# A change to a kernel

A Trainium2 kernel in raw Bass. Each change is traced through the code before it is run; then its result is given, and at the end why.

## The inputs

From the reference program:

~~~python
kernel_name = 'mk_decoder_postln_d1_seqx_r4_60ae14'
~~~

The reference program's inputs, by name, type and shape:

~~~text
x: float32 [8, 512, 256]
ctx_1024: float32 [8, 1601, 256]
mask_Bx1x1xS2_bf1: bool [8, 1, 1, 1601]
L0_attn_Wq: float32 [256, 256]
L0_attn_bq: float32 [256]
L0_attn_Wk: float32 [256, 256]
L0_attn_Wv: float32 [256, 256]
L0_attn_bv: float32 [256]
L0_attn_Wo: float32 [256, 256]
L0_attn_bo: float32 [256]
L0_attn_lna_w: float32 [256]
L0_attn_lnc_w: float32 [16]
L0_attn_lnd_w: float32 [16]
L0_attn_Wlq: float32 [16, 16]
L0_attn_blq: float32 [16]
L0_attn_Wlk: float32 [16, 16]
L0_attn_blk: float32 [16]
L0_attn_Wlv: float32 [16, 16]
L0_attn_blv: float32 [16]
L0_attn_temp: float32 []
L0_attn_threshold: float32 []
L0_attn_factor: float32 []
L0_xattn_Wq: float32 [256, 256]
L0_xattn_Wk: float32 [256, 256]
L0_xattn_Wv: float32 [256, 256]
L0_xattn_Wo: float32 [256, 256]
L0_ffn_W_base: float32 [256, 256]
L0_ffn_b_base: float32 [256]
L0_ffn_W_enc: float32 [8, 256, 64]
L0_ffn_b_enc: float32 [8, 64]
L0_ffn_W_dec: float32 [8, 64, 256]
L0_ffn_b_dec: float32 [8, 256]
L0_ffn_W_down: float32 [8, 256, 64]
L0_ffn_b_down: float32 [8, 64]
L0_ffn_W_up: float32 [8, 64, 256]
L0_ffn_b_up: float32 [8, 256]
L0_ffn_connected_idx: int32 [8]
~~~

## The kernel

This version passes the check below. Parts that the changes do not touch are left out, as marked.

~~~python
from contextlib import ExitStack
import concourse.bass as bass
from concourse import mybir
F32 = mybir.dt.float32
BF16 = mybir.dt.bfloat16
U8 = mybir.dt.uint8
I32 = mybir.dt.int32
ALU = mybir.AluOpType
ACT = mybir.ActivationFunctionType
AX = mybir.AxisListType
P = 128
B, T, D = 8, 512, 256
H, HD = 16, 16
S2 = 1601
QT = T // P
CH = D // P
HC = P // HD
GH = 4
NG = HC // GH
ITERS = 3
TOK = B * HD
EPS = 1e-5
SRING, MRING = 2, 2
# ... lines 24 to 31 left out
R_MAX = (49, 48)
ROWS = (99, 113)
# ... lines 34 to 46 left out
    def __init__(self, first, order, end=()):
        self.first, self.order, self.end = first, Order(order), frozenset(end)
# ... lines 49 to 51 left out
        self.index = {n: i for i, n in enumerate(self.names)}
    def before(self, name):
        return self.index[name]
    def after(self, name):
        return self.index[name] + 1
def sbuf(nc, stack, name, shape, dt=F32):
    return stack.enter_context(nc.sbuf_tensor(name, shape, dt))
def program(nc, g):
    with ExitStack() as whole:
        g.sem = lambda name: whole.enter_context(nc.semaphore(name))
        banks = whole.enter_context(nc.psum_tensor("banks", [P, 6, T], F32))
        g.banks = banks
        g.mx = [banks[:, 4 + i, :] for i in range(2)]
        g.scores = [banks[:, i, :] for i in range(SRING)]
        g.max_scores = [banks[:, SRING + 2 * i:SRING + 2 * i + 2, :] for i in range(MRING)]
        g.av = whole.enter_context(nc.psum_tensor("values", [P, T], F32))
        g.W = whole.enter_context(nc.psum_tensor("work", [P, T], F32))
        g.ident = sbuf(nc, whole, "ident", [P, P])
        g.ident_b = sbuf(nc, whole, "ident_b", [P, P], BF16)
        g.mhalf = sbuf(nc, whole, "mhalf", [P, 2 * H])
        g.attn_dram = nc.dram_tensor("attn_dram", (B, HD, D), F32, kind="Internal").ap()
        g.part_dram = nc.dram_tensor("parts_dram", (CH, PARTS, P, T), BF16, kind="Internal").ap()
        g.kpart_dram = nc.dram_tensor("key_parts_dram", (CH, PARTS, P, S2), BF16, kind="Internal").ap()
        g.flat_dram = nc.dram_tensor("flat_dram", (2, SP_), BF16, kind="Internal").ap()
# ... lines 76 to 81 stand in the diff
COLUMNS = HC + TOK + 2 * CH
SP_ = XKT * P
PIECES = ((0, 401), (401, 400), (801, 400), (1201, 400))
NP = len(PIECES)
HP = HC // 2
WHOLE, REST = divmod(S2, T)
MAX_A_PAIR = QT * WHOLE + 1
MXG = GH // 2 * MAX_A_PAIR
MAX_A_SLOT = MXG // XKT
KBUF = 4
LEAD = 4
NE, EH, ER = 8, 64, 64
NPAIR = NE * EH // P
GROUPS = CH * NG
# ... lines 96 to 103 left out
def short_self_attention(nc, g, s, view, beside):
    ident, av, sem = g.ident, g.av, g.sem
    bank = [g.banks[:, i, :] for i in range(6)]
    def sb(name, shape, dt=F32):
        return sbuf(nc, s, name, shape, dt)
    x, xn, xnT = view["x"], view["xn"], view["xnT"]
    wq, wk, wv, wo = view["wq"], view["wk"], view["wv"], view["wo"]
# ... lines 111 to 119 left out
    head = colv[:, 0:HC]
# ... lines 121 to 134 left out
    stats = sb("s_stats", [TOK, 6])
    meanvar = sb("s_meanvar", [TOK, 2])
# ... lines 137 to 143 stand in the diff
    proj = view["proj"]
    rowt, qT, cq, kT, vT = view["rowt"], view["qT"], view["cq"], view["kT"], view["vT"]
    sqk, sqq, ksM, vbd, pr, pT = view["sqk"], view["sqq"], view["ksM"], view["vbd"], view["pr"], view["pT"]
# ... lines 147 to 204 left out
        for dst, src in ((x, g.x_head), (ident[:], g.c_ident), (rowv[:], g.rows.broadcast_to([TOK, ROW_VECTORS]))):
            sp.dma_start(dst, src).then_inc(early, 16)
        for dst, src in ((wq, g.WqT), (wk, g.WkT)):
# ... lines 208 to 320 left out
        def transposes(out, pieces):
            for i, src in enumerate(pieces):
                last = pe.transpose(out[:, i * TOK:(i + 1) * TOK], src, ident[:])
            return last
# ... lines 325 to 494 left out
        for row, i in ((BQ_CENTRED, 0), (BK_CENTRED, 1)):
            v.tensor_scalar(heads(row), bl[0:1, i, :].unsqueeze(1).broadcast_to([1, HC, HD]), bmean[0:1, i:i + 1], None,
                            ALU.subtract)
        for row, i in ((BK, 1), (BV, 2)):
# ... lines 499 to 617 left out
        v.tensor_copy(proj[:], bank[1][:, 0:D]).then_inc(proj_in, 2)
# ... lines 619 to 625 stand in the diff
        xqT, xkT, xvT, xoT, wbase = (sb(n, [P, CH, D]) for n in ("xqT", "xkT", "xvT", "xoT", "wbase"))
        wenc = sb("wenc", [P, CH, NE, EH])
        wdecT = sb("wdecT", [P, CH, NE * EH])
        gram = sb("gram", [P, NPAIR, P])
        wdb = sb("wdec_bdec", [P, NPAIR])
# ... lines 631 to 645 left out
        kst = sb("xk_stacks", [P, CH, HP, 2, SP_], BF16)
        qst = sb("xq_stacks", [P, CH, HP, 2, T], BF16)
# ... lines 648 to 658 stand in the diff
        qrest = sb("xq_rest", [P, T])
# ... lines 660 to 670 stand in the diff
        l8 = sb("l8", [P, NE])
# ... lines 672 to 674 left out
        stats = sb("xstats", [P, 2, QT, 6])
# ... lines 676 to 679 left out
        made = sem("x_made")
# ... lines 681 to 692 stand in the diff
                "mxd": sem(f"{stage}_max_made"),
                "mxr": sem(f"{stage}_max_read"),
                "comb_ready": sem(f"{stage}_max_parts"),
                "mrow_out": sem(f"{stage}_max_rows_out"),
                "max_in": sem(f"{stage}_max_in"),
                "w_full": sem(f"{stage}_work_full"),
                "w_free": sem(f"{stage}_work_free"),
# ... lines 700 to 715 left out
        front, loop = signals("front"), signals("loop")
        loop["mv_ready"]["x2"], loop["rstd_ready"]["x2"] = sem("x_meanvar_x2"), sem("x_rstd_x2")
        loop["normed"]["x2"] = sem("x_normed_x2")
# ... lines 719 to 732 stand in the diff
            (("kproj", 6, NEXT), 1), (("kproj", 7, NEXT), 1), (("v", 4, NEXT), 2), (("v", 5, NEXT), 2),
# ... lines 734 to 736 left out
        AT_END = [(job, part, parts) for job, parts in SLOT_END for part in range(parts)]
# ... lines 738 to 741 left out
        def norm_steps(step, what, first, last, rel):
            return [(step, what, q, rel) for q in range(first, last)]
# ... lines 744 to 754 stand in the diff
            50: norm_steps("apply", "y", 2, 4, PREV),
# ... lines 756 to 787 left out
        VECTOR_BESIDE = {"": {0: ("kproj", 0, 0)}, "queries": {1: ("kproj", 1, 0), 2: ("kproj", 3, 0)},
                         "scores": {1: ("kproj", 2, 0), 2: ("qproj rest", 0, 0)}}
# ... lines 790 to 797 stand in the diff
# ... lines 798 to 802 left out
                nc.tensor.wait_ge(on["w_free"], taken)
            elif not ph.first:
                nc.tensor.wait_ge(front["w_free"], len(FIRST.order.names))
        def transposes(W, src, c):
            for q in range(QT):
                last = nc.tensor.transpose(W[:, q * P:(q + 1) * P], src[:, q, c * P:(c + 1) * P], ident[:])
            return last
        def units(part, parts, n):
            return range(n * part // parts, n * (part + 1) // parts)
        def rows_of(W, lhs, rhs, half, these, extra=None):
            steps = CH + (extra is not None)
            for n in these:
                i, c = divmod(n, steps)
                q = 2 * half + i
                left, right = (lhs[:, c, q * P:(q + 1) * P], rhs[:, c, :]) if c < CH else (
                    extra[0][:, q * P:(q + 1) * P], extra[1][:])
                last = nc.tensor.matmul(W[:, i * D:(i + 1) * D], left, right, start=c == 0, stop=c == steps - 1)
            return last
        def pe_job(ph, job, part=0, parts=1):
# ... lines 822 to 825 left out
            W = g.W[:]
# ... lines 827 to 833 left out
            elif name in ("qproj rest", "qproj head"):
                if name == "qproj rest":
                    pe.wait_ge(rest_in, CH)
                else:
                    pe.wait_ge(on["w_free"], ph.order.after(("x1T head", 0, 0)))
                some = slice(P, T) if name == "qproj rest" else slice(0, P)
# ... lines 840 to 854 stand in the diff
                last = rows_of(W, x2T, wbase, i, units(part, parts, 2 * (CH + 1)), (midT, wup))
            elif name == "kproj":
                c, piece = divmod(i, NP)
# ... lines 858 to 894 left out
            elif name == "mid":
                if part == 0:
# ... lines 897 to 908 stand in the diff
                    last = pe.transpose(W[:, n * P:(n + 1) * P], wdec[:, n, i * P:(i + 1) * P], ident[:])
            elif name == "gw":
                if part == 0:
                    pe.wait_ge(on["w_free"], ph.order.after(("wdT", 1, 0)))
# ... lines 913 to 924 left out
        def pair_number(first, of, x):
            return MXG * of + x - (0 if first else MXG + AHEAD)
# ... lines 927 to 946 left out
        def pe_next_pair(of, x):
            n = pair_number(False, of, x)
            if x == 0 and of % NG == 0:
                nc.tensor.wait_ge(on["stacked"], 16 * NTOP * (of // NG))
# ... lines 951 to 956 stand in the diff
            k, gr = divmod(m % GROUPS, NG)
            if t == 0 and m and j == 0:
# ... lines 959 to 968 stand in the diff
            m, t = divmod(sl, XKT)
            b, kg = divmod(m, GROUPS)
            k, gr = divmod(kg, NG)
# ... lines 972 to 984 left out
        def pe_slot(m, t):
# ... lines 986 to 1007 stand in the diff
            act.wait_ge(on["w_full"], ph.order.after(job))
# ... lines 1009 to 1016 stand in the diff
                act.activation(hT[:, i, :], W[:], ACT.Relu, bias=benc[:, i:i + 1]).then_inc(on["w_free"], 1)
# ... lines 1018 to 1060 left out
        def act_later(ph, job):
# ... lines 1062 to 1067 left out
            elif name == "qproj":
                act.wait_ge(on["w_free"], ph.order.after(job))
                act.activation(qpart[:, 1, :], qrest[:], ACT.Copy).then_inc(on["qmid"], 1)
            elif name in ("qproj rest", "qproj head"):
# ... lines 1072 to 1102 stand in the diff
                nc.scalar.wait_ge(summed, sl - 1)
# ... lines 1104 to 1111 left out
            act_exp(m, t, 2)
# ... lines 1113 to 1123 stand in the diff
            ins.then_inc(own["dve"], 1)
        def dve_settle():
            nc.vector.wait_ge(own["dve"], links["dve"])
        def dve_link(ins):
            dve_mark(ins)
            dve_settle()
        def dve_step(ph, step):
# ... lines 1131 to 1148 left out
            elif name == "apply":
                if q == 0:
                    v.wait_ge(on["rstd_ready"][of], rstd_count(what, b))
                last = v.tensor_scalar(x[:, q, :], x[:, q, :], meanvar[:, n, q, 0:1], rstd[:, n, q:q + 1],
# ... lines 1153 to 1158 stand in the diff
            return max(b, 1) if what == "x1" else 2 * b + (1 if what == "x2" else 2)
# ... lines 1160 to 1184 left out
                v.tensor_copy(adp[:], sc[0:1, 2:3]).then_inc(adp_ready, 1)
# ... lines 1186 to 1192 stand in the diff
            W = g.W[:]
            W2 = W[:].rearrange("p (q d) -> p q d", q=2)
            if name == "kproj":
                n = PIECES[i % NP][1]
                use = 2 * NP * (b - 1 if b else 0) + i
# ... lines 1198 to 1221 left out
                v.tensor_tensor(x2[:, 2 * i:2 * i + 2, :], W2, x2[:, 2 * i:2 * i + 2, :], ALU.add).then_inc(on["w_free"], 1)
            elif name == "v":
# ... lines 1224 to 1230 left out
                else:
                    rows = S2 - tiles[0] * P
# ... lines 1233 to 1239 stand in the diff
                    v.tensor_tensor(lrows[:, 0, :].rearrange("p (n e) -> p n e", e=2),
# ... lines 1241 to 1245 left out
                    last.then_inc(lrows_ready, 1)
# ... lines 1247 to 1294 stand in the diff
            todo = pairs_at(m, t)
            parts = t == XKT - LEAD and m + 1 < B * GROUPS
            if parts:
                dve_max_parts(MAIN, m + 1, 0)
            if in_between(sl):
                dve_job(MAIN, in_between(sl))
# ... lines 1301 to 1308 stand in the diff
                dve_job(MAIN, ends_at(sl))
# ... lines 1310 to 1361 left out
        def sp_key_parts(i, use, these=(0, 1, 2)):
# ... lines 1363 to 1371 left out
        def sp_query_parts(i, use, some=slice(0, T), these=(0, 1, 2)):
# ... lines 1373 to 1377 left out
        def sp_key_stacks(b, c, top, some=slice(0, S2)):
# ... lines 1379 to 1384 left out
            if top and some.start == 0:
                for par in range(2):
                    row = R_MASK[par]
                    nc.sync.dma_start(kst[row:row + 1, c, :, par, :],
                                      g.mask_dram[b:b + 1].unsqueeze(1).broadcast_to([1, HP, SP_])).then_inc(on["stacked"], 16)
        def sp_query_stacks(c, top, some=slice(0, T), done=None):
            for j in range(TOP) if top else range(TOP, len(QPART)):
                src = g.part_dram[c, QPART[j]][:, some].rearrange("(h e d) n -> e d h n", e=2, d=HD)
                for par in range(2):
# ... lines 1394 to 1400 stand in the diff
            if b or c:
                before = GROUPS * b - (NG if c == 0 else 0)
                if before:
                    nc.sync.wait_ge(made, GH * XKT * before)
# ... lines 1405 to 1410 stand in the diff
                nc.sync.wait_ge(out_done, 16 * b)
            nc.sync.dma_start(x2[:], g.x1_dram[b].rearrange("(q p) d -> p q d", p=P)).then_inc(x1_in, 16)
# ... lines 1413 to 1424 left out
        def sp_store_out(b):
            nc.sync.wait_ge(on["normed"]["x2"], 2 * b + 2)
            nc.sync.dma_start(g.out[b].rearrange("(q p) d -> p q d", p=P), x2[:]).then_inc(out_done, 16)
        def sp_free_key_dram(b, c):
            nc.sync.wait_ge(on["stacked"], 16 * NTOP * (2 * (b - 1) + c))
# ... lines 1430 to 1462 stand in the diff
        def with_head(x):
# ... lines 1464 to 1576 left out
        def act_first(jobs):
            for n, job in enumerate(jobs):
                if n:
                    act_later(FIRST, jobs[n - 1])
                act_job(FIRST, job)
            act_first_later(jobs[-1:])
# ... lines 1583 to 1667 left out
        def spare(h2, par, n):
            return kst[:, 1, h2, par, 0:2 * n].bitcast(F32)
        squares = spare(1, 1, ITERS * D)
        states = [spare(0, 0, ITERS * D), spare(0, 1, ITERS * D)]
        view = {
# ... lines 1673 to 1679 stand in the diff
            "vT": [two(states[1][:, i * D:(i + 1) * D]) for i in range(ITERS)],
# ... lines 1681 to 1683 left out
                      for i in range(2)],
# ... lines 1685 to 1691 stand in the diff
        g.attn_out = sem("x_attention_out")
        own_self = s.enter_context(ExitStack())
        self_sp, self_pool, self_act, self_pe, self_dve = short_self_attention(nc, g, own_self, view, beside)
        def sp_front(sp):
# ... lines 1696 to 1703 left out
            sp.wait_ge(front["normed"]["x1"], 2)
            sp_store_x1(0)
            sp.wait_ge(g.attn_out, 16)
# ... lines 1707 to 1712 stand in the diff
            sp.wait_ge(front["qparts_out"], 144)
            sp.wait_ge(flat_in[1], N_FLAT)
            sp.wait_ge(front["stacked"], 16 * NTOP_FIRST)
# ... lines 1716 to 1718 left out
        def pool_front(pool):
# ... lines 1720 to 1723 left out
                pool_klow(i, 0)
# ... lines 1725 to 1736 stand in the diff
# ... lines 1737 to 1739 left out
        def dve_front(dve):
            self_dve(dve)
            v = nc.vector
            for n, (of, x) in enumerate(first_pairs):
# ... lines 1744 to 1748 left out
                if n == 5:
                    dve.wait_ge(kept, 1)
# ... lines 1751 to 1759 stand in the diff
# ... lines 1760 to 1783 left out
        t_oT_made, t_oT_in = sem("t_outputs_transposed"), [sem(f"t_outputs_transposed_in{c}") for c in range(CH)]
        t_xo_made, t_normed = sem("t_projected"), sem("t_normed")
# ... lines 1786 to 1788 left out
# ... lines 1789 to 1794 stand in the diff
        tail_mid = (g.W[:], g.banks[:, 4, :])
        tail_y = (g.banks[:, 2:4, 0:D], g.banks[:, 0:2, 0:D])
# ... lines 1797 to 1811 stand in the diff
# ... lines 1812 to 1848 left out
            for i in range(2):
                pe.wait_ge(t_mid_in, i + 1)
                for half in range(2):
                    q = 2 * i + half
                    one = pe.matmul(tail_y[i][:, half, :], midT[:, q * P:(q + 1) * P], wup[:],
                                    start=False, stop=True)
                one.then_inc(t_y_made, 1)
# ... lines 1856 to 1862 stand in the diff
            for i in range(NPAIR):
                act.wait_ge(t_enc_made, i + 1)
                a.activation(hT[:, i, :], tail_enc[i], ACT.Relu, bias=benc[:, i:i + 1]).then_inc(t_enc_in, 1)
# ... lines 1866 to 1869 left out
# ... lines 1870 to 1876 stand in the diff
                for q in range(2 * i, 2 * i + 2):
                    dve_mark(v.bn_stats(stats[:, 1, q, :], x2[:, q, :]))
            def normed(what):
                dve_step(MAIN, ("aggr", what, 0, last))
                dve.wait_ge(on["rstd_ready"]["x2"], rstd_count(what, last))
                for q in range(QT):
                    v.tensor_scalar(x2[:, q, :], x2[:, q, :], meanvar[:, 1, q, 0:1], rstd[:, 1, q:q + 1],
                                    ALU.subtract, ALU.mult).then_inc(t_normed, 1)
# ... lines 1885 to 1894 stand in the diff
            normed("x2")
# ... lines 1896 to 1972 left out
    head = np.arange(P)[:, None] // HD == np.arange(HC)[None]
# ... lines 1974 to 2019 left out
~~~

## The check

Each version is built for the chip and then run in the instruction-level simulator with its race detector on. The run must end, and the outputs must be finite and agree with the reference within bounds. A version can fail by a data race, a semaphore race, a deadlock, NaN or inf, wrong values, a read of memory that it has not written, or a refusal by the build. The simulator fills memory that was never written with NaN and refuses most reads of bytes that still belong to an earlier tile.

## Change 1, to the kernel above

~~~diff
--- before.py
+++ after.py
@@ -76,6 +76,7 @@
         g.mask_dram = nc.dram_tensor("mask_dram", (B, SP_), BF16, kind="Internal").ap()
         g.x1_dram = nc.dram_tensor("x1_dram", (B, T, D), F32, kind="Internal").ap()
         g.max_dram = nc.dram_tensor("max_dram", (2 * GH * QT, P), BF16, kind="Internal").ap()
+        g.rsum_dram = nc.dram_tensor("rsum_dram", (2, GH, T), F32, kind="Internal").ap()
         cross_attention_and_ffn(nc, g)
 XKT = -(-S2 // P)
 ROW_VECTORS = D + 5 * HD + ITERS + 2
@@ -137,7 +138,7 @@
     mx = sb("s_max", [TOK, H])
     rsum = sb("s_rsum", [TOK, H])
     outs = sb("s_outs", [TOK, ITERS, D])
-    adiff = sb("s_abs_diff", [TOK, D])
+    adiff = view["adiff"]
     asum = sb("s_abs_sum", [TOK, 1])
     ones = sb("s_ones", [P, P])
     diff, lim, keep, other = (sb(n, [P, 1]) for n in ("s_diff", "s_lim", "s_keep", "s_other"))
@@ -619,7 +620,6 @@
     return self_sp, self_pool, self_act, self_pe, self_dve
 def cross_attention_and_ffn(nc, g):
     sem, W, ident, ident_b, scores, pairs, av = g.sem, g.W, g.ident, g.ident_b, g.scores, g.max_scores, g.av
-    Wb = W[:].bitcast(BF16)
     with ExitStack() as s:
         def sb(name, shape, dt=F32):
             return sbuf(nc, s, name, shape, dt)
@@ -648,11 +648,13 @@
         vals = sb("xv_rows", [P, CH, XKT, HC, HD + 1])
         probs = sb("xprobs", [P, 2, GH, T])
         oS = sb("xo_unnormed", [P, T])
-        rz = sb("xrsum", [P, QT, GH])
-        nmp = sb("xneg_max_pieces", [P, 2, GH // 2, 2, QT, WHOLE + 1])
+        oT = sb("xo_by_dims", [P, CH, T])
+        rs = sb("xrsum", [P, 2, GH * T // P])
+        rz = sb("xrsum_last", [P, QT, GH])
+        nmp = sb("xneg_max_pieces", [P, 2, 2, GH // 2, QT, WHOLE + 1])
         nm = sb("xneg_max", [P, GH * QT])
-        comb = sb("xneg_max_parts", [P, 2, GH * QT], BF16)
-        mrow = sb("xneg_max_rows", [2 * GH * QT, P], BF16)
+        comb = sb("xneg_max_parts", [P, 2, 2, GH // 2 * QT], BF16)
+        mrow = sb("xneg_max_rows", [P, 2 * GH * QT], BF16)
         kpart = sb("xk_parts", [P, KBUF, PARTS, PIECES[0][1]], BF16)
         krest = sb("xk_rest", [P, KBUF, PIECES[0][1]])
         qpart = sb("xq_parts", [P, PARTS, T], BF16)
@@ -660,11 +662,11 @@
         xa = sb("xa", [P, QT, D])
         at = sb("attn_rows", [HD, D])
         xT = sb("xT", [P, CH, T])
-        ox = sb("ox", [P, QT, D])
         x2 = sb("x2", [P, QT, D])
         x2T = sb("x2T", [P, CH, T])
         hT = sb("hT", [P, NPAIR, T])
         err = sb("err", [P, 2, T])
+        rsb = err[:, 1, :]
         loss = sb("loss", [P, NPAIR])
         lrows = sb("loss_rows", [P, 1 + CH, NE])
         xsum = sb("x2_sums", [P, CH])
@@ -681,12 +683,18 @@
         exped = sem("x_exped")
         summed = sem("x_summed")
         evac = sem("x_values_out")
+        moved = sem("x_outputs_moved")
+        inverted = sem("x_sums_inverted")
+        rs_out = sem("x_inverses_out")
+        spread = sem("x_inverses_spread")
+        scaled = sem("x_outputs_scaled")
         x1_in = sem("x_x1_in")
         lrows_ready = sem("x_loss_rows")
         adp_ready = sem("x_adapter")
         adp_in = sem("x_adapter_in")
         out_done = sem("x_out")
         own = {e: sem(f"x_own_{e}") for e in ("dve", "pool")}
+        N_MOVED = 16 * (1 + GH)
         def signals(stage):
             x1 = {w: {"x1": sem(f"{stage}_{w}_x1")} for w in ("meanvar", "rstd", "normed")}
             return {
@@ -719,14 +727,12 @@
         on = dict(front)
         NOW, NEXT, PREV = 0, 1, -1
         IN_BETWEEN = {
-            1: ("otr", 3, PREV), 2: ("oT", 0, PREV), 4: ("oT", 1, PREV), 8: ("x1T", 0, NEXT), 10: ("max", 1, NOW),
-            11: ("x1T", 1, NEXT), 12: ("x2T", 0, PREV), 14: ("otr", 0, NOW), 16: ("x2T", 1, PREV), 18: ("v", 3, NOW),
-            23: ("max", 2, NOW), 27: ("otr", 1, NOW), 35: ("loss", 0, PREV), 36: ("max", 3, NOW),
-            41: ("otr", 2, NOW), 49: ("max", 0, NEXT),
+            8: ("x1T", 0, NEXT), 11: ("x1T", 1, NEXT), 14: ("x2T", 0, PREV), 16: ("x2T", 1, PREV), 18: ("v", 3, NOW),
+            35: ("loss", 0, PREV),
         }
         SLOT_END = [
-            (("kproj", 0, NEXT), 1), (("kproj", 1, NEXT), 1), (("v", 0, NOW), 2), (("xo", 0, PREV), 2),
-            (("xo", 1, PREV), 2), (("v", 1, NOW), 2), (("kproj", 2, NEXT), 1), (("kproj", 3, NEXT), 1),
+            (("kproj", 0, NEXT), 1), (("kproj", 1, NEXT), 1), (("v", 0, NOW), 2), (("v", 1, NOW), 2),
+            (("xo", 0, PREV), 2), (("xo", 1, PREV), 2), (("kproj", 2, NEXT), 1), (("kproj", 3, NEXT), 1),
             (("qproj", 0, NEXT), 2), (("v", 2, NOW), 2), (("enc", 0, PREV), 2), (("gram", 0, PREV), 2),
             (("enc", 1, PREV), 2), (("kproj", 4, NEXT), 1), (("gram", 1, PREV), 2), (("enc", 2, PREV), 2),
             (("gram", 2, PREV), 3), (("enc", 3, PREV), 2), (("gram", 3, PREV), 2), (("kproj", 5, NEXT), 1),
@@ -744,11 +750,15 @@
         def choose_steps(first, last):
             return [("choose", "adapter", n, PREV) for n in range(first, last)]
         VECTOR_WORK = {
+            1: [("invert", "o", 3, PREV)], 4: [("scale", "o", 3, PREV), ("aggr", "x1", 0, NEXT)],
+            14: [("invert", "o", 0, NOW)], 18: [("scale", "o", 0, NOW)],
+            27: [("invert", "o", 1, NOW)], 32: [("scale", "o", 1, NOW)],
+            40: [("invert", "o", 2, NOW)], 44: [("scale", "o", 2, NOW)],
             2: norm_steps("stats", "x1", 0, 2, NEXT), 3: norm_steps("stats", "x1", 2, 4, NEXT),
-            4: [("aggr", "x1", 0, NEXT)], 5: norm_steps("apply", "x1", 0, 2, NEXT),
-            6: norm_steps("apply", "x1", 2, 4, NEXT), 7: norm_steps("stats", "x2", 0, 2, PREV),
-            8: norm_steps("stats", "x2", 2, 4, PREV), 9: [("aggr", "x2", 0, PREV)],
-            10: norm_steps("apply", "x2", 0, 2, PREV), 11: norm_steps("apply", "x2", 2, 4, PREV),
+            5: norm_steps("apply", "x1", 0, 2, NEXT),
+            6: norm_steps("apply", "x1", 2, 4, NEXT), 8: norm_steps("stats", "x2", 0, 2, PREV),
+            9: norm_steps("stats", "x2", 2, 4, PREV), 10: [("aggr", "x2", 0, PREV)],
+            11: norm_steps("apply", "x2", 0, 2, PREV), 12: norm_steps("apply", "x2", 2, 4, PREV),
             35: choose_steps(0, 4), 36: choose_steps(4, 8), 37: choose_steps(8, CHOOSE_STEPS),
             45: norm_steps("stats", "y", 0, 2, PREV), 47: norm_steps("stats", "y", 2, 4, PREV),
             48: [("aggr", "y", 0, PREV)], 49: norm_steps("apply", "y", 0, 2, PREV),
@@ -790,8 +800,7 @@
         BESIDE = [("kproj", i, 0) for i in range(NP)] + [("qproj rest", 0, 0)]
         AFTER = [("x1T head", 0, 0), ("qproj head", 0, 0)]
         BETWEEN_TILES = {5: ("kproj", 4, 0), 8: ("kproj", 5, 0), 11: ("v", 4, 0), 14: ("kproj", 6, 0), 17: ("v", 5, 0),
-                         20: ("kproj", 7, 0), 22: ("v", 6, 0), 24: ("qproj", 1, 0), MXG + 1: ("max", 0, 0),
-                         MXG + 2: ("v", 7, 0), MXG + 4: ("v", 0, 0), MXG + 6: ("v", 1, 0)}
+                         20: ("kproj", 7, 0), 22: ("v", 6, 0), 24: ("qproj", 1, 0), MXG + 2: ("v", 7, 0), MXG + 4: ("v", 0, 0), MXG + 6: ("v", 1, 0)}
         FIRST = Phase(True, [*BESIDE, *AFTER, *BETWEEN_TILES.values()])
         last = B - 1
         MAIN = Phase(False, work_in_order())
@@ -840,15 +849,13 @@
                 for kin in range(CH):
                     last = pe.matmul(W[:, some], xqT[:, kin, i * P:(i + 1) * P], xT[:, kin, some],
                                      start=kin == 0, stop=kin == CH - 1)
-            elif name == "oT":
-                last = transposes(W, ox, i)
             elif name == "x2T":
                 pe.wait_ge(on["normed"]["x2"], 2 * b + 1)
                 last = transposes(W, x2, i)
             elif name == "xo":
                 if part == 0:
-                    pe.wait_ge(on["w_free"], ph.order.after(("oT", 1, b)))
-                last = rows_of(W, x2T, xoT, i, units(part, parts, 2 * CH))
+                    pe.wait_ge(scaled, GROUPS * (b + 1))
+                last = rows_of(W, oT, xoT, i, units(part, parts, 2 * CH))
             elif name == "y":
                 if part == 0:
                     pe.wait_ge(on["w_free"], ph.order.after(("mid", 0, b)))
@@ -897,12 +904,6 @@
                     pe.wait_ge(adp_in, 64 * (b + 1))
                 for kin in units(part, parts, CH):
                     last = pe.matmul(W[0:ER, :], wdown[:, kin, :], x2T[:, kin, :], start=kin == 0, stop=kin == CH - 1)
-            elif name == "max":
-                pe.wait_ge(on["comb_ready"], max(GROUPS * b + i, 1))
-                last = pe.transpose(Wb[0:2 * GH * QT, 0:P], comb[:].rearrange("p a b -> p (a b)"), ident_b[:])
-            elif name == "otr":
-                pe.wait_ge(evac, GROUPS * b + i + 1)
-                last = transposes(W, oS[:].rearrange("p (q n) -> p q n", q=QT), 0)
             elif name == "wdT":
                 pe.wait_ge(loaded, N_LOADS)
                 for n in units(part, parts, NPAIR):
@@ -951,6 +952,14 @@
             if n < MRING:
                 nc.tensor.wait_ge(front["mxr"], MXG + AHEAD - MRING + n + 1)
             pe_pair(of, x, n)
+        LAST_SCORE = GH * XKT * (B * GROUPS - 1)
+        LAST_RING = SRING + 2 * MRING
+        def score_bank(n):
+            if n < LAST_SCORE:
+                return scores[n % SRING], SRING
+            place = n - LAST_SCORE
+            before = SRING if place < SRING else LAST_RING if place >= LAST_RING else n + 1
+            return g.banks[:, place % LAST_RING, :], before
         def pe_scores(m, t, j):
             pe = nc.tensor
             n = GH * (XKT * m + t) + j
@@ -959,10 +968,13 @@
                 pe.wait_ge(on["max_in"], 32 * m)
                 if gr == 0:
                     pe.wait_ge(on["stacked_low"], 16 * NLOW * (m // NG))
-            if n >= SRING:
-                pe.wait_ge(exped, n - SRING + 1)
+            at, ring = score_bank(n)
+            if n >= ring:
+                pe.wait_ge(exped, n - ring + 1)
+            if n == LAST_SCORE + SRING:
+                pe.wait_ge(on["mxr"], pair_number(False, B * GROUPS, 0))
             h2, par = gr * GH // 2 + j // 2, j % 2
-            pe.matmul(scores[n % SRING], kst[0:ROWS[par], k, h2, par, t * P:(t + 1) * P], qst[0:ROWS[par], k, h2, par, :],
+            pe.matmul(at, kst[0:ROWS[par], k, h2, par, t * P:(t + 1) * P], qst[0:ROWS[par], k, h2, par, :],
                       start=True, stop=True).then_inc(made, 1)
         def pe_values(sl):
             pe = nc.tensor
@@ -986,22 +998,24 @@
             sl = XKT * m + t
             short = in_between(sl)
             job, part, parts = at_end(sl)
-            pe_scores(m, t, 0)
-            pe_scores(m, t, 1)
+            final = m == B * GROUPS - 1
+            for j in range(GH if final else GH // 2):
+                pe_scores(m, t, j)
             if sl:
                 pe_values(sl - 1)
             if short:
                 pe_job(MAIN, short)
             for one in pairs_at(m, t):
                 pe_next_pair(*one)
-            pe_scores(m, t, 2)
-            pe_scores(m, t, 3)
+            if not final:
+                pe_scores(m, t, 2)
+                pe_scores(m, t, 3)
             if job:
                 pe_job(MAIN, job, part, parts)
         def act_job(ph, job):
             act = nc.scalar
             name, i, b = job
-            on_scalar = ("oT", "x1T", "x2T", "kproj", "qproj", "enc", "mid", "wdT", "gw", "x1T head", "qproj rest",
+            on_scalar = ("x1T", "x2T", "kproj", "qproj", "enc", "mid", "wdT", "gw", "x1T head", "qproj rest",
                          "qproj head")
             if name not in on_scalar and not (ph.first and name == "v"):
                 return
@@ -1009,8 +1023,6 @@
             W = g.W[:]
             if name == "x1T":
                 act.activation(xT[:, i, :], W[:], ACT.Copy).then_inc(on["w_free"], 1)
-            elif name == "oT":
-                act.activation(x2T[:, i, :], W[:], ACT.Copy).then_inc(on["w_free"], 1)
             elif name == "x2T":
                 act.activation(x2T[:, i, :], W[:], ACT.Copy, accum_out=xsum[:, i:i + 1]).then_inc(on["w_free"], 1)
             elif name == "enc":
@@ -1072,31 +1084,16 @@
                 some = slice(P, T) if name == "qproj rest" else slice(0, P)
                 act.wait_ge(on["w_free"], ph.order.after(job))
                 act.activation(qpart[:, 1, some], qrest[:, some], ACT.Copy).then_inc(on["qmid"], 1)
-        def max_job(of):
-            b, i = divmod(of, GROUPS)
-            return ("max", i, b)
-        def act_max_out(ph, of):
-            nc.scalar.wait_ge(on["w_free"], ph.order.after(max_job(of)))
-            nc.scalar.dma_start(g.max_dram, mrow[:]).then_inc(on["mrow_out"], 16)
-        def act_max_in(of, n):
-            k, gr = divmod(of % GROUPS, NG)
-            nc.scalar.wait_ge(on["mrow_out"], 16 * n)
-            src = g.max_dram.rearrange("(r j e q) n -> e r j (q n)", r=2, j=GH // 2, e=2)
-            for par in range(2):
-                row = R_MAX[par]
-                nc.scalar.dma_start(qst[row:row + 2, k, gr * GH // 2:(gr + 1) * GH // 2, par, :],
-                                    src[par]).then_inc(on["max_in"], 16)
         def act_values_out(m):
             nc.scalar.wait_ge(summed, XKT * (m + 1))
             if m:
-                b, i = divmod(m - 1, GROUPS)
-                nc.scalar.wait_ge(on["w_full"], MAIN.order.after(("otr", i, b)))
+                nc.scalar.wait_ge(moved, N_MOVED * m)
             nc.scalar.activation(oS[:], av[:], ACT.Copy).then_inc(evac, 1)
         def act_exp(m, t, j):
             sl = XKT * m + t
             n = GH * sl + j
             nc.scalar.wait_ge(made, n + 1)
-            nc.scalar.activation(probs[:, sl % 2, j, :], scores[n % SRING], ACT.Exp).then_inc(exped, 1)
+            nc.scalar.activation(probs[:, sl % 2, j, :], score_bank(n)[0], ACT.Exp).then_inc(exped, 1)
         def act_slot(m, t):
             sl = XKT * m + t
             if sl > 1:
@@ -1113,11 +1110,6 @@
             act_exp(m, t, 3)
             if ends_at(sl):
                 act_job(MAIN, ends_at(sl))
-            if m + 1 < B * GROUPS:
-                if t == XKT - LEAD + 1:
-                    act_max_out(MAIN, m + 1)
-                if t == XKT - LEAD + 2:
-                    act_max_in(m + 1, m + 1)
         links = {"dve": 0}
         def dve_mark(ins):
             links["dve"] += 1
@@ -1153,6 +1145,16 @@
                                        ALU.subtract, ALU.mult)
                 if q == QT - 1:
                     last.then_inc(on["normed"][of], 1)
+            elif name == "invert":
+                m = GROUPS * b + q
+                v.wait_ge(moved, N_MOVED * (m + 1))
+                v.reciprocal(rs[:, m % 2, :], rs[:, m % 2, :]).then_inc(inverted, 1)
+            elif name == "scale":
+                m = GROUPS * b + q
+                k, half = divmod(q, NG)
+                these = slice(half * P // 2, (half + 1) * P // 2)
+                v.wait_ge(spread, 16 * (m + 1))
+                v.tensor_tensor(oT[these, k, :], oT[these, k, :], rsb[these, :], ALU.mult).then_inc(scaled, 1)
             else:
                 dve_choose(q)
         def rstd_count(what, b):
@@ -1186,7 +1188,7 @@
         def dve_job(ph, job):
             v = nc.vector
             name, i, b = job
-            on_vector = ("kproj", "qproj", "xo", "y", "gram", "loss", "max", "otr", "qproj rest", "qproj head")
+            on_vector = ("kproj", "qproj", "xo", "y", "gram", "loss", "qproj rest", "qproj head")
             if name not in on_vector and not (name == "v" and not ph.first):
                 return
             v.wait_ge(on["w_full"], ph.order.after(job))
@@ -1233,7 +1235,7 @@
                     v.tensor_copy(vals[0:rows, c, tiles[0], :, 0:HD],
                                   W[0:rows, 0:P].rearrange("p (h d) -> p h d", d=HD)).then_inc(on["w_free"], 1)
             elif name == "gram":
-                v.scalar_tensor_tensor(err[:, i % 2, :], W[:], wdb[:, i:i + 1], hT[:, i, :], ALU.add, ALU.mult,
+                v.scalar_tensor_tensor(err[:, 0, :], W[:], wdb[:, i:i + 1], hT[:, i, :], ALU.add, ALU.mult,
                                        accum_out=loss[:, i:i + 1]).then_inc(on["w_free"], 1)
                 if i == NPAIR - 1:
                     v.wait_ge(on["w_free"], ph.order.after(job))
@@ -1247,48 +1249,39 @@
             elif name == "loss":
                 v.tensor_copy(l8[:], W[:, 0:NE]).then_inc(on["w_free"], 1)
                 v.wait_ge(on["w_free"], ph.order.after(job))
-            elif name == "max":
-                of = GROUPS * b + i
-                if of >= 2:
-                    v.wait_ge(on["mrow_out"], 16 * (of - 1))
-                elif of == 1:
-                    v.wait_ge(front["mrow_out"], 16)
-                v.tensor_copy(mrow[:], Wb[0:2 * GH * QT, 0:P]).then_inc(on["w_free"], 1)
-            elif name == "otr":
-                w4 = W[:].rearrange("p (q j r) -> p q j r", q=QT, r=2 * HD)
-                dve_link(v.reciprocal(rz[:], w4[:, :, :, HD]))
-                v.tensor_tensor(ox[:, :, i * GH * HD:(i + 1) * GH * HD].rearrange("p q (j d) -> p q j d", d=HD),
-                                w4[:, :, :, 0:HD], rz[:].unsqueeze(3).broadcast_to([P, QT, GH, HD]),
-                                ALU.mult).then_inc(on["w_free"], 1)
         def dve_pair(of, x, n):
             j2, y = divmod(x, MAX_A_PAIR)
             nc.vector.wait_ge(on["mxd"], n + 1)
             if y < QT * WHOLE:
                 q, piece = divmod(y, WHOLE)
-                nc.vector.tensor_reduce(nmp[:, of % 2, j2, :, q, piece], pairs[n % MRING][:, :, :], AX.X, ALU.max,
+                nc.vector.tensor_reduce(nmp[:, of % 2, :, j2, q, piece], pairs[n % MRING][:, :, :], AX.X, ALU.max,
                                         negate=True).then_inc(on["mxr"], 1)
             else:
-                nc.vector.tensor_reduce(nmp[:, of % 2, j2, :, :, WHOLE],
+                nc.vector.tensor_reduce(nmp[:, of % 2, :, j2, :, WHOLE],
                                         pairs[n % MRING][:, :, 0:QT * REST].rearrange("p e (q n) -> p e q n", q=QT),
                                         AX.X, ALU.max, negate=True).then_inc(on["mxr"], 1)
         def dve_next_pair(of, x):
             dve_pair(of, x, pair_number(False, of, x))
         def dve_max_parts(ph, of, step):
             v = nc.vector
+            by_parity = nm[:].rearrange("p (e n) -> p e n", e=2)
             if step == 0:
                 v.wait_ge(on["mxr"], pair_number(ph.first, of + 1, 0))
-                dve_mark(v.tensor_reduce(nm[:], nmp[:, of % 2, :, :, :, :].rearrange("p j e q n -> p (j e q) n"), AX.X,
+                dve_mark(v.tensor_reduce(nm[:], nmp[:, of % 2, :, :, :, :].rearrange("p e j q n -> p (e j q) n"), AX.X,
                                          ALU.min))
             elif step == 1:
-                if of >= 2:
-                    v.wait_ge(on["w_full"], ph.order.after(max_job(of - 1)))
-                elif of == 1:
-                    v.wait_ge(front["w_full"], FIRST.order.after(max_job(0)))
                 dve_settle()
-                dve_mark(v.tensor_copy(comb[:, 0, :], nm[:]))
+                dve_mark(v.tensor_copy(comb[:, :, 0, :], by_parity))
             elif step == 2:
                 dve_settle()
-                v.tensor_tensor(comb[:, 1, :], nm[:], comb[:, 0, :], ALU.subtract).then_inc(on["comb_ready"], 1)
+                dve_mark(v.tensor_tensor(comb[:, :, 1, :], by_parity, comb[:, :, 0, :], ALU.subtract))
+            else:
+                if of >= 2:
+                    v.wait_ge(on["mrow_out"], 16 * (of - 1))
+                elif of == 1:
+                    v.wait_ge(front["mrow_out"], 16)
+                dve_settle()
+                v.transpose(mrow[:], comb[:].rearrange("p e r n -> p (e r n)")).then_inc(on["comb_ready"], 1)
         def dve_slot(m, t):
             sl = XKT * m + t
             steps = vector_work_at(sl)
@@ -1301,8 +1294,8 @@
             if todo:
                 dve_next_pair(*todo[0])
             if parts:
-                dve_max_parts(MAIN, m + 1, 1)
-                dve_max_parts(MAIN, m + 1, 2)
+                for step in range(1, 4):
+                    dve_max_parts(MAIN, m + 1, step)
             if todo:
                 dve_next_pair(*todo[1])
             if ends_at(sl):
@@ -1394,7 +1387,47 @@
                     row = stack_row(j, par)
                     nc.sync.dma_start(qst[row:row + HD, c, :, par, some],
                                       src[par]).then_inc(done or (on["stacked"] if top else on["stacked_low"]), 16)
-        def sp_stacks(b, c):
+        def sp_max_rows(of):
+            sp, first = nc.sync, of == 0
+            if of == 1:
+                sp.wait_ge(front["max_in"], 32)
+            elif of:
+                sp.wait_ge(on["max_in"], 32 * (of - 1))
+            n = max(of, 1)
+            sp.wait_ge(on["comb_ready"], n)
+            sp.dma_start(g.max_dram.rearrange("r (b c) -> b r c", c=32), mrow[:]).then_inc(on["mrow_out"], 16)
+            sp.wait_ge(on["mrow_out"], 16 * n)
+            k, gr = divmod(of % GROUPS, NG)
+            src = g.max_dram.rearrange("(e r j q) n -> e r j (q n)", r=2, j=GH // 2, e=2)
+            for par in range(2):
+                row = R_MAX[par]
+                sp.dma_start(qst[row:row + 2, k, gr * GH // 2:(gr + 1) * GH // 2, par, :],
+                             src[par]).then_inc(on["max_in"], 16)
+        def half_rows(m):
+            k, half = divmod(m % GROUPS, NG)
+            return k, slice(half * P // 2, (half + 1) * P // 2)
+        def sp_move_outputs(m):
+            sp = nc.sync
+            k, half = divmod(m % GROUPS, NG)
+            sp.wait_ge(evac, m + 1)
+            if m >= GROUPS:
+                sp.wait_ge(on["w_full"], MAIN.order.after(("xo", 1, m // GROUPS - 1)))
+            sp.dma_start(rs[:, m % 2, :], oS[HD::2 * HD, :].rearrange("j (s x) -> j s x", x=GH * T // P)).then_inc(moved, 16)
+            for j in range(GH):
+                row = half * P // 2 + j * HD
+                sp.dma_start(oT[row:row + HD, k, :], oS[2 * HD * j:2 * HD * j + HD, :]).then_inc(moved, 16)
+        def sp_spread_inverses(m):
+            sp = nc.sync
+            k, these = half_rows(m)
+            sp.wait_ge(inverted, m + 1)
+            if m >= 2:
+                sp.wait_ge(spread, 16 * (m - 1))
+            sp.dma_start(g.rsum_dram[m % 2].rearrange("j (s x) -> (j s) x", x=GH * T // P), rs[:, m % 2, :]).then_inc(rs_out, 16)
+            sp.wait_ge(rs_out, 16 * (m + 1))
+            if m >= 2:
+                sp.wait_ge(scaled, m - 1)
+            sp.dma_start(rsb[these, :], g.rsum_dram[m % 2].unsqueeze(1).broadcast_to([GH, HD, T])).then_inc(spread, 16)
+        def sp_stacks(b, c, between=None):
             if b:
                 sp_key_parts_out(2 * (b - 1) + 1 + c)
                 nc.sync.wait_ge(on["qparts_out"], 48 * (2 * (b - 1) + 1 + c))
@@ -1405,6 +1438,8 @@
             for top in (True, False):
                 sp_query_stacks(c, top)
                 sp_key_stacks(b, c, top)
+                if top and between is not None:
+                    sp_spread_inverses(between)
         def sp_load_x1(b):
             nc.sync.wait_ge(on["x1_out"], 16 * b) if b else None
             if b:
@@ -1430,33 +1465,53 @@
             nc.sync.wait_ge(on["stacked_low"], 16 * NLOW * (2 * (b - 1) + c))
         def sp_batch(b):
             nxt, prev = b + 1, b - 1
+            m = GROUPS * b
+            use = 2 * NP * b
             if b == 0:
                 sp_load_x(1)
             if prev >= 0:
+                sp_move_outputs(m - 1)
                 sp_load_x1(prev)
-            sp_stacks(b, 1)
+            sp_stacks(b, 1, m - 1 if prev >= 0 else None)
             if nxt < B:
-                use = 2 * NP * b
                 if b:
                     sp_free_key_dram(nxt, 0)
                 sp_key_parts(0, use)
                 sp_key_parts(1, use + 1)
                 sp_store_x1(nxt)
+            sp_max_rows(m + 1)
+            if nxt < B:
                 sp_key_parts(2, use + 2)
                 sp_key_parts(3, use + 3)
+            sp_move_outputs(m)
+            if nxt < B:
                 sp_query_parts(0, uses_before(0, nxt))
+            sp_spread_inverses(m)
+            sp_max_rows(m + 2)
+            if nxt < B:
                 sp_free_key_dram(nxt, 1)
                 sp_key_parts(4, use + 4)
                 if nxt + 1 < B:
                     sp_load_ctx(nxt + 1)
-                sp_stacks(nxt, 0)
+            sp_move_outputs(m + 1)
+            if nxt < B:
+                sp_stacks(nxt, 0, m + 1)
                 if nxt + 1 < B:
                     sp_load_x(nxt + 1)
                 sp_key_parts(5, use + 5)
+            else:
+                sp_spread_inverses(m + 1)
+            sp_max_rows(m + 3)
+            if nxt < B:
                 sp_key_parts(6, use + 6)
                 sp_key_parts(7, use + 7)
             if prev >= 0:
                 sp_adapter(prev, adp_in)
+            sp_move_outputs(m + 2)
+            sp_spread_inverses(m + 2)
+            if nxt < B:
+                sp_max_rows(m + 4)
+            if prev >= 0:
                 sp_store_out(prev)
             if nxt < B:
                 sp_query_parts(1, uses_before(1, nxt))
@@ -1673,7 +1728,7 @@
             "x": rows_view(0), "proj": rows_view(1), "xn": rows_view(2), "xnT": two(rows_view(3)),
             "qT": two(rows_view(0)), "cq": two(rows_view(2)),
             "wq": x2T[:, 0, :].rearrange("p (c d) -> p c d", c=CH), "wk": x2T[:, 1, :].rearrange("p (c d) -> p c d", c=CH),
-            "wv": ox[:, 0:2, :], "wo": ox[:, 2:4, :],
+            "wv": oT[:, 0, :].rearrange("p (c d) -> p c d", c=CH), "wo": oT[:, 1, :].rearrange("p (c d) -> p c d", c=CH),
             "rowt": qst[0:1, 1, :, :, :].rearrange("p h e n -> p (h e n)").bitcast(F32)[:, 0:N_BIAS * P].rearrange(
                 "p (n m) -> p n m", m=P),
             "kT": [two(states[0][:, i * D:(i + 1) * D]) for i in range(ITERS)],
@@ -1685,7 +1740,7 @@
             "vbd": [one.rearrange("p c t -> p (c t)").rearrange("p (n k m) -> p n k m", n=PAIRS, k=QUADS)
                     for one in (x2T[:], err[:], hT[:, 2:4, :])],
             "rkx": wdecT[:].rearrange("p c m -> p (c m)")[:, 0:ITERS * D].rearrange("p (n h d) -> p n h d", n=ITERS, d=HD),
-            "pr": oS[:], "pT": spare(1, 0, T).rearrange("p (k t) -> p k t", t=TOK),
+            "pr": oS[:], "adiff": rsb[:, 0:D], "pT": spare(1, 0, T).rearrange("p (k t) -> p k t", t=TOK),
             "m8": oS[:].bitcast(U8)[0:B, 0:S2],
             "mb": hT[:].rearrange("p j t -> p (j t)").bitcast(BF16)[0:B, 0:SP_],
         }
@@ -1707,6 +1762,7 @@
             sp.dma_start(ctx[1][:], g.ctxT[1].rearrange("(c p) n -> p c n", p=P)).then_inc(loop["c_in"], 16)
             for i in range(NP, 2 * NP):
                 sp_key_parts(i, i)
+            sp_max_rows(0)
             sp_query_parts(1, 2)
             sp.wait_ge(front["x1_out"], 16)
             sp_key_parts_out(2)
@@ -1725,12 +1781,7 @@
             pool_qlow(1, 0)
         def act_front(act):
             self_act(act)
-            jobs = [*AFTER, *BETWEEN_TILES.values()]
-            at_max = jobs.index(("max", 0, 0))
-            act_first(jobs[:at_max])
-            act_max_out(FIRST, 0)
-            act_max_in(0, 1)
-            act_first(jobs[at_max + 1:])
+            act_first([*AFTER, *BETWEEN_TILES.values()])
         KEEP_STACKS, KEEP_NORM, KEEP_ADAPTER = 18, 15, 18
         kept = sem("kept_busy")
         def pe_keep_busy(pe, n, bank):
@@ -1751,9 +1802,8 @@
                     dve_link(v.memset(av[:], 0.0))
                     dve.wait_ge(zeroed, N_ZEROS)
                 if n == MXG:
-                    for step in range(3):
+                    for step in range(4):
                         dve_max_parts(FIRST, 0, step)
-                    dve_job(FIRST, ("max", 0, 0))
                 elif n - 1 in BETWEEN_TILES and n < MXG:
                     dve_job(FIRST, BETWEEN_TILES[n - 1])
                 dve_pair(of, x, n)
@@ -1789,6 +1839,8 @@
         t_down_in, t_mid_made, t_mid_in = sem("t_adapter_down_in"), sem("t_mid"), sem("t_mid_in")
         t_y_made = sem("t_result")
         tail_w = (g.W[:], g.banks[:, 4, :])
+        tail_xo = [g.banks[:, q, 0:D] for q in range(QT)]
+        ox = rsb.rearrange("p (q n) -> p q n", q=QT)
         tail_enc = [g.banks[:, i, :] for i in range(NPAIR)]
         tail_gram = (g.banks[:, 5, :], g.av[:], g.W[:], g.banks[:, 4, :])
         tail_loss = g.banks[:, 5, 0:NE]
@@ -1797,15 +1849,20 @@
         def pe_tail(pe):
             pe.wait_ge(loop["mxr"], pair_number(False, B * GROUPS, 0))
             pe.wait_ge(loop["w_free"], len(MAIN.order.names))
+            def xo(c, first, last):
+                for q in range(first, last):
+                    one = pe.matmul(tail_xo[q], oT[:, c, q * P:(q + 1) * P], xoT[:, c, :], start=c == 0, stop=c == CH - 1)
+                return one
+            pe.wait_ge(scaled, B * GROUPS - 1)
+            xo(0, 0, 2)
             pe.wait_ge(evac, B * GROUPS)
             transposes(g.W[:], oS[:].rearrange("p (q n) -> p q n", q=QT), 0).then_inc(t_otr_made, 1)
+            xo(0, 2, QT)
             pe.wait_ge(t_ox_in, 1)
-            for c in range(CH):
-                transposes(tail_w[c], ox, c).then_inc(t_oT_made, 1)
-            for one in t_oT_in:
+            transposes(tail_w[1], ox, 0).then_inc(t_oT_made, 1)
+            for i, one in enumerate(t_oT_in):
                 pe.wait_ge(one, 1)
-            for i in range(2):
-                rows_of(tail_w[i], x2T, xoT, i, range(2 * CH)).then_inc(t_xo_made, 1)
+                xo(1, 2 * i, 2 * i + 2).then_inc(t_xo_made, 1)
             pe_keep_busy(pe, KEEP_NORM, g.banks[:, 5, :])
             for q in range(QT):
                 pe.wait_ge(t_normed, q + 1)
@@ -1856,7 +1913,7 @@
         def act_tail(act):
             a = nc.scalar
             act.wait_ge(t_oT_made, 1)
-            a.activation(x2T[:, 0, :], tail_w[0], ACT.Copy).then_inc(t_oT_in[0], 1)
+            a.activation(oT[P // 2:P, 1, 0:T // 2], tail_w[1][P // 2:P, 0:T // 2], ACT.Copy).then_inc(t_oT_in[0], 1)
             for c in range(CH):
                 act.wait_ge(t_x2T_made, c + 1)
                 a.activation(x2T[:, c, :], tail_w[c], ACT.Copy, accum_out=xsum[:, c:c + 1]).then_inc(t_x2T_in, 1)
@@ -1870,7 +1927,7 @@
         def dve_tail(dve):
             v = nc.vector
             def added(what, i):
-                src = tail_w[i].rearrange("p (q d) -> p q d", q=2) if what == "x2" else tail_y[i]
+                src = g.banks[:, 2 * i:2 * i + 2, 0:D] if what == "x2" else tail_y[i]
                 dve.wait_ge(t_xo_made if what == "x2" else t_y_made, i + 1)
                 these = slice(2 * i, 2 * i + 2)
                 dve_link(v.tensor_tensor(x2[:, these, :], src, x2[:, these, :], ALU.add))
@@ -1885,10 +1942,10 @@
             dve.wait_ge(t_otr_made, 1)
             w4 = g.W[:].rearrange("p (q j r) -> p q j r", q=QT, r=2 * HD)
             dve_link(v.reciprocal(rz[:], w4[:, :, :, HD]))
-            v.tensor_tensor(ox[:, :, 3 * GH * HD:4 * GH * HD].rearrange("p q (j d) -> p q j d", d=HD), w4[:, :, :, 0:HD],
+            v.tensor_tensor(ox[:, :, GH * HD:2 * GH * HD].rearrange("p q (j d) -> p q j d", d=HD), w4[:, :, :, 0:HD],
                             rz[:].unsqueeze(3).broadcast_to([P, QT, GH, HD]), ALU.mult).then_inc(t_ox_in, 1)
-            dve.wait_ge(t_oT_made, 2)
-            v.tensor_copy(x2T[:, 1, :], tail_w[1]).then_inc(t_oT_in[1], 1)
+            dve.wait_ge(t_oT_made, 1)
+            v.tensor_copy(oT[P // 2:P, 1, T // 2:T], tail_w[1][P // 2:P, T // 2:T]).then_inc(t_oT_in[1], 1)
             dve.wait_ge(x1_in, 16 * B)
             for i in range(2):
                 added("x2", i)
~~~

### Trace

1. Inventory, in diff order.
- `rsum_dram` (2,4,512) is added, `adiff` becomes a view, `Wb` goes.
- `ox` goes. `oT`, `rs` and `rsb = err[:,1,:]` come. `nmp`, `comb` and `mrow` are reshaped.
- New semaphores: `moved`, `inverted`, `rs_out`, `spread`, `scaled`, with `N_MOVED` = 80.
- Schedules: jobs `max`, `otr` and `oT` leave W, `xo` moves later, and vector steps `invert` and `scale` appear.
- PE: `xo` reads `oT`; the last group's scores use a six-bank ring.
- ACT: the max DMAs go, and `act_values_out` waits on `moved`.
- DVE: `gram` writes `err[:,0]`, and a DVE transpose fills `mrow`.
- SP: `sp_max_rows`, `sp_move_outputs` and `sp_spread_inverses` are woven into `sp_batch`.
- Views `wv`, `wo` and `adiff` move. The front loses its max job. The tail is reworked.

2. Space. `ox` (4 KiB) is exchanged for `oT` (4 KiB). `rs` adds 128 B, `mrow` falls from 256 B to 64 B, and `s_abs_diff` (1 KiB) goes. Usage shrinks.

3. Does the max path keep its indices? `nmp` is [P,2,e,j,q,4]. The reduction gives `nm` as (e j q), 16 columns. `comb` is (e r n) with n = 8, 32 columns. The Trainium skill's VectorE page gives DVE transpose as independent 32×32 blocks, so mrow[32b+r,c] = comb[32b+c,r]. The store `"r (b c) -> b r c"` puts that at max_dram[r,32b+c]. The load `"(e r j q) n -> e r j (q n)"` matches the column order, and `src[par]` is [2,2,512], as is its destination. The indices agree.

4. Can `mrow`, `comb` or `max_dram` be overwritten early? Step 3 waits `mrow_out` at 16*(of-1), or the front semaphore for of=1. `comb` is rewritten by the engine that read it, behind step 1's `dve_settle()`, which waits for step 0's marked reduce, issued after the transpose that read `comb`. Before its store, `sp_max_rows(of)` waits `max_in` at 32*(of-1), so the previous two loads are complete. For of=1 it waits front `max_in` 32, then loop `comb_ready` 1. For of=2 it needs loop `max_in` 32 and `comb_ready` 2. PE's `max_in` 32*m is met. Each RAW between the DVE steps has `dve_settle()`.

5. Output path, m=0. ACT copies `oS` and raises `evac` to 1. SP moves `oS[16::32]`, partitions 16, 48, 80 and 112, as [4,32,16] into the 128 × 16 elements of `rs`, and four 16-row blocks into `oT`: 16*5 = 80. Row half*64 + j*16 of chunk k is the old `ox` column i*64 + j*16. `invert` waits 80. The spread stores `rs`, waits `rs_out` 16, and broadcasts each head over 16 rows. `scale` waits 16. The source and destination APs group dimensions differently but hold equal element counts: 2048, 2048 and 64×512.

6. Reuse, m=2. `rs[:,0]` is rewritten only after SP passed `rs_out` 16 in spread 0. `rsum_dram[0]` waits `spread` 16, and `rsb[0:64]` waits `scaled` 1. Could partial increments of spread 1 meet that `spread` wait? Spread 1 was issued after `inverted` 2, and DVE raised that only after passing `scale` 0's wait on spread 0. The count is clean. `oS` is rewritten only after `moved` 80*m.

7. `oT` across batches: move 4 waits `w_full` after ("xo",1,0), so PE has finished reading. `xo` of batch b waits `scaled` 4*(b+1); scale 3 runs at slot 4 and `xo` begins at slot 6.

8. Do the x2 statistics precede their data? The list places v0 at slots 2-3, v1 at 4-5, xo0 at 6-7, xo1 at 8-9. `stats x2 2,4` is at slot 9, xo1's own slot. In `dve_slot`, the lines from `steps = ...` to `dve_job(MAIN, ends_at(sl))` run no step, so the steps come after the end job. Slot 9 therefore sees xo1's sum. Apply at 11 and 12 precedes x2T at 14.

9. SP order against deadlock, batch b≥1: move m-1 (slot 0 or 1), the stacks with spread m-1 inside (invert at 1, scale at 4), keys 0 and 1, x1 store (apply at 6), max m+1 (slot 9), keys 2 and 3 (10, 11), move m (after 13), queries, spread m (invert 14, scale 18), max m+2 (22), key 4 (22), move m+1 (26), stacks with spread m+1 (27), key 5 (34), max m+3 (35), adapter (37), move m+2 (39), spread, max m+4 (48), `store_out` (50). Each wait's producer comes before the first consumer of what SP issues after it. In the front, `sp_max_rows(0)` follows key parts whose jobs precede pair 26, so no cycle appears.

10. Last-group scores. LAST_SCORE = 4*13*31 = 1612, even, so place 0 keeps bank 0 and waits for n-2. Places 2-5 take banks 2-5, with no `exped` wait but `mxr` at `pair_number(False,32,0)`, every pair read. Place 6 waits `exped` n-5, freeing bank 0. `act_exp` uses the same `score_bank`. The ring closes.

11. `adiff` overlays `err[:,1,0:256]`, which also lies in `vbd[1]`. Is a live `vbd[1]` overwritten? The self-attention lines that decide are left out. A difference of outputs 1 and 0 would follow the matmul that reads it; nothing printed shows an earlier write.

12. Tail. `xo(0,0,2)` opens groups in banks 0 and 1, the others in 2 and 3; each q has its own bank, so no `first_mm` clears another's bits. `ox` columns 64:128 are new and 0:64 hold old finite inverses; only transposed rows 64:128 are copied. `oT[64:128,1]` is filled in two column halves, and `xo(1,...)` waits for each half separately. `scaled` 31 covers m=0..30.

13. The two half copies, ACT's from `tail_w[1][64:, 0:256]` and DVE's from `[64:, 256:512]`, both wait only `t_oT_made` 1. Both read bank 4, quadrants 2 and 3. The Trainium skill's PSUM page says that concurrent ACT and DVE reads of one bank and quadrant collide on silicon. As memory accesses they are reads only, of disjoint bytes, so no data dependency is left unordered. The printed check names a race detector; whether it counts read against read in one bank is not printed. This is the real exposure.

14. Weighing: the slot protocols, counts and layouts all close. The riskiest new access is the paired bank-4 read, whose bytes are disjoint and whose consumers wait on `t_oT_in`; after it comes the unseen `adiff` overlay. The forecast is a pass, with a bank conflict as the main alternative.

Verdict before the run: it passes the check (chance of passing: 62 in 100).

### Result

The version failed with a data race.

~~~text
PsumBankConflict: PSUM bank conflict (core 0): Activation READ(banks) and the earlier DVE READ(banks) both use PSUM bank 4, partitions 64-95, and nothing orders them: the earlier instruction is DVE instruction #1709 and engine Activation is only synchronized with DVE instructions through #1708.
Prior Instruction I-18343 : DVE TensorCopy wait:S[t_outputs_transposed]>=1 out=[dt.float32@xo_by_dims_set+66304:[[1024, 64], [1, 256]]] in=[dt.float32@banks_set+198912:[[3072, 64], [1, 256]]]  update:S[t_outputs_transposed_in1]++1
Current Instruction I-14888 : ACT Activation wait:S[t_outputs_transposed]>=1 out=[dt.float32@xo_by_dims_set+66048:[[1024, 64], [1, 256]]] in=[dt.float32@banks_set+198656:[[3072, 64], [1, 256]], 0, 1, 0] func=ActivationFunctionType.Copy  update:S[t_outputs_transposed_in0]++1
~~~

## Trying a fix

Step 13 found it: the ACT `Activation` and DVE #1709 `TensorCopy` both wait only `t_oT_made` 1 and read `tail_w[1]`, bank 4, partitions 64-95. A repair can separate the banks or order the reads; `g.W`, free after `t_ox_in`, lets each half keep its engine.

~~~diff
--- before.py
+++ after.py
@@ -1860,5 +1860,8 @@
             xo(0, 2, QT)
             pe.wait_ge(t_ox_in, 1)
-            transposes(tail_w[1], ox, 0).then_inc(t_oT_made, 1)
+            for i in range(2):
+                for q in range(2 * i, 2 * i + 2):
+                    one = pe.transpose(tail_w[i][:, q * P:(q + 1) * P], ox[:, q, :], ident[:])
+                one.then_inc(t_oT_made, 1)
             for i, one in enumerate(t_oT_in):
                 pe.wait_ge(one, 1)
@@ -1914,5 +1917,5 @@
             a = nc.scalar
             act.wait_ge(t_oT_made, 1)
-            a.activation(oT[P // 2:P, 1, 0:T // 2], tail_w[1][P // 2:P, 0:T // 2], ACT.Copy).then_inc(t_oT_in[0], 1)
+            a.activation(oT[P // 2:P, 1, 0:T // 2], tail_w[0][P // 2:P, 0:T // 2], ACT.Copy).then_inc(t_oT_in[0], 1)
             for c in range(CH):
                 act.wait_ge(t_x2T_made, c + 1)
@@ -1945,5 +1948,5 @@
             v.tensor_tensor(ox[:, :, GH * HD:2 * GH * HD].rearrange("p q (j d) -> p q j d", d=HD), w4[:, :, :, 0:HD],
                             rz[:].unsqueeze(3).broadcast_to([P, QT, GH, HD]), ALU.mult).then_inc(t_ox_in, 1)
-            dve.wait_ge(t_oT_made, 1)
+            dve.wait_ge(t_oT_made, 2)
             v.tensor_copy(oT[P // 2:P, 1, T // 2:T], tail_w[1][P // 2:P, T // 2:T]).then_inc(t_oT_in[1], 1)
             dve.wait_ge(x1_in, 16 * B)
~~~

ACT now reads only `g.W` and DVE only bank 4, and PE fills bank 4 while ACT may read `g.W`, so no bank is shared. Both earlier DVE reads of `g.W` end before `t_ox_in`. Counts 1 and 2 match the two increments. The x2T transposes reuse both banks only after `t_oT_in` and `t_normed`. The remaining risk is a later fault in the tail's omitted lines or wrong values, which the stopped run could have hidden. Chance of passing: 84 in 100.

The patched version passed the check.

The run confirms that with ACT on `g.W` and DVE on bank 4 the check passes; the patched version was not run on a chip. The patch cures the fault: the two copies stay unordered and may still overlap, because they share no bank. It gives up only the single-bank destination of the transposes, at the price of one more `t_oT_made` increment. The three hunks were run only together. The printed lines show no second place to mend.

## Why change 1 failed

The deciding rule is in the Trainium skill's PSUM page: two engines may not access one bank and 32-partition quadrant together, reads against reads and disjoint columns included. Before the change the two evacuations were kept apart by their banks: ACT read `tail_w[0]`, which is `g.W`, and DVE read `tail_w[1]`.

A chip would be harmed if the reads overlapped: the same page measured ScalarE-read against VectorE-read raising `PSUM_COLLISION`, with wrong data.

The trace in hindsight. Step 13 had the right pair and rule, then set it aside: "As memory accesses they are reads only, of disjoint bytes, so no data dependency is left unordered", and "whether it counts read against read in one bank is not printed". The check's fault list does not name PSUM bank conflicts, but it names a data race, and the rule counts reads against reads. The two waits on `t_oT_made` at 1 then settle it. Step 14 ranked it only as the main alternative.

Step 12 closed the same two halves by their `oT` columns, "`xo(1,...)` waits for each half separately", without asking about the bank they are read from.

Step 11's `adiff` overlay was left open; the runs report nothing there, and the patched version leaves it alone.

To carry over. When a change splits one PSUM evacuation between ACT and DVE, compare bank and 32-partition quadrant rather than bytes: two reads of disjoint columns in one bank and one quadrant need an ordering wait, separate banks or separate quadrants.
